# Graph mixing layer with top-two routed experts and a shared expert

A Trainium2 kernel in raw Bass, and a series of changes to it. Each change is traced through the code, then its result is given.

The kernel mixes 16 batches of 512 rows over their adjacency, routes each row to two of eight experts, and adds a shared expert, using fp16 high and low parts for the experts' matmuls. `steps` runs each engine through a five-stage pipeline over 20 steps, with steps 0 to 3 and 14 to 19 unrolled and the middle in `Fori`. The two groups of 10 and 6 batches are counted with `count_own`, PE's `count` and `count_out`, and `make_tables` turns the counts into 47 and 31 expert blocks. Four early shared batches, begun in the last steps, are followed by the 78 expert blocks and the remaining 12 shared batches. Explicit semaphores such as `sh_h`, `sh_split`, `sh_down`, `sh_comb`, `counted` and `tables` order the engines over two-slot SBUF buffers and the eight PSUM banks in `ps`.

## The inputs

The reference program's inputs, by name, type and shape:

~~~text
x: float32 [16, 512, 128]
adj: float32 [16, 512, 512]
L0_gnn_W_t: float32 [128, 128]
L0_gnn_b_t: float32 [128]
L0_gnn_W_h: float32 [128, 128]
L0_gnn_theta: float32 [128, 128]
L0_ffn_Wr: float32 [128, 8]
L0_ffn_W1s: float32 [128, 512]
L0_ffn_b1s: float32 [512]
L0_ffn_W2s: float32 [512, 128]
L0_ffn_b2s: float32 [128]
L0_ffn_W1p: float32 [8, 128, 512]
L0_ffn_b1p: float32 [8, 512]
L0_ffn_W2p: float32 [8, 512, 128]
L0_ffn_b2p: float32 [8, 128]
~~~

## The kernel

This version passes the check below. Parts that the changes do not touch are left out, as marked.

~~~python
from contextlib import ExitStack
import concourse.bass as bass
from concourse import mybir
ALU = mybir.AluOpType
ACT = mybir.ActivationFunctionType
AX = mybir.AxisListType
F32 = mybir.dt.float32
F16 = mybir.dt.float16
I32 = mybir.dt.int32
P = 128
WS = 64.0
BLK = 256
GROUP_BATCHES = (10, 6)
GROUPS = len(GROUP_BATCHES)
RING = 11
AHEAD = 6
EARLY = 4
ADDS_IN_C = 4
BIG = 1.0e30
LN_EPS, DEG_EPS = 1e-5, 1e-6
HET = 5
MIX_HOM, MIX_OUT, MIX_ELU, MIX_X2, MIX_STATS, MIX = 4, 5, 6, 7, 8, 9
R_MASK, R_GAP, R_RANK_READ, R_IDX, ROUTE = 12, 13, 16, 19, 22
def build(nc, x, adj, W_t, b_t, W_h, theta, Wr, W1s, b1s, W2s, b2s, W1p, b1p, W2p, b2p, out):
    NB, S, D = x.shape
    T = S // P
    F = W1s.shape[1]
    FC = F // P
    E = Wr.shape[1]
    assert D == P and S == 512 and F == 512 and E == 8 and NB == sum(GROUP_BATCHES) and NB % 2 == EARLY % 2 == 0
    FIRST = [sum(GROUP_BATCHES[:g]) for g in range(GROUPS + 1)]
    REG = NB * S + BLK
    NBLKS = [(2 * n * S - E) // BLK + E for n in GROUP_BATCHES]
    NBLKS[-1] += sum(NBLKS) % 2
    BLK0 = [sum(NBLKS[:g]) for g in range(GROUPS + 1)]
    NK, MOST = sum(NBLKS), max(NBLKS)
    BG = max(GROUP_BATCHES)
    PADROW = E * REG
    MAXB = BG * S // BLK
    rows = nc.dram_tensor("expert_rows", (PADROW + BLK, 2 * D), F16, kind="Internal").ap()
    ys = [nc.dram_tensor(f"expert_out{g}", (NBLKS[g] * BLK, D), F32, kind="Internal").ap() for g in range(GROUPS)]
    xc_dram = nc.dram_tensor("xn2_t", (NB * P, 2 * S), F16, kind="Internal").ap()
    with ExitStack() as ctx:
        def sb(name, shape, dt=F32):
            return ctx.enter_context(nc.sbuf_tensor(name, shape, dt))
        def sem(name):
            return ctx.enter_context(nc.semaphore(name))
        def sem2(name):
            return [sem(name + "_even"), sem(name + "_odd")]
        ps = ctx.enter_context(nc.psum_tensor("ps", [P, 8, 512], F32))
# ... lines 51 to 164 left out
        COUNTS = 4
        TABLES = 11
        def back(half, par, n):
            q = (par - n) % 2
            h = half + (par - n - q) // 2
            return 2 * h + q, h, q
        def known(b):
            return isinstance(b, int)
        def parts(b):
            return [not (known(b) and not 0 <= b - n < NB) for n in range(5)]
        def steps(eng, body):
            for half in (0, 1):
                body(half)
            with eng.Fori(2, NB // 2 - 1) as half:
                body(half)
            for half in range(NB // 2 - 1, NB // 2 + 2):
                body(half)
        def add_after(n):
            return (n - 5) // 3 if n >= 5 and (n - 5) % 3 == 0 and (n - 5) // 3 < ADDS_IN_C else None
        def adds(i):
            left, periods = NB - ADDS_IN_C, NB - EARLY
            return [ADDS_IN_C + n for n in range(left) if round(n * (periods - 1) / (left - 1)) == i]
        def final_in(i):
            def whole(i):
                added = [b for n in range(i + 1) for b in adds(n)]
                return 0 if i < 0 else min(EARLY + i + 1, ADDS_IN_C + len(added))
            return range(whole(i - 1), whole(i))
        CUTS = {1: (0,), 2: (1, 2), 3: (3, 4), NB - 1: (5,), NB: (6,), NB + 1: (7, 8)}
        def cut_in(step):
            return CUTS.get(step, ()) if known(step) else ()
        def cut_order(n):
            return (n - 1) % (E + 1)
        block = ctx.enter_context(nc.Block())
        @block.sync
        def _(sp):
            def x_load(b, turn, p):
                if not (known(b) and b < 2):
                    sp.wait_ge(xn_done, b - 1)
                sp.dma_start(xin[:, p], x[bass.ds(b, 1)].rearrange("a (t p) d -> p (a t) d", p=P)).then_inc(x_in[p], 16)
            def adj_load(b, turn, p):
# ... lines 205 to 214 left out
            def x2_save(b, turn, p):
                sp.wait_ge(mix, MIX * b + MIX_X2)
                sp.dma_start(x2_all[:, bass.ds(b, 1), :], x2[:, p].rearrange("p t d -> p (t d)")).then_inc(x2_saved[p], 16)
            def xc_save(b, turn, p):
                sp.wait_ge(xc_out, b + 1)
                sp.dma_start(xc_dram[bass.ds(b * P, P), :], xc[:, p].rearrange("p h s -> p (h s)")).then_inc(xc_saved[p], 16)
            def keep_save(b, turn, p):
                sp.wait_ge(route, ROUTE * (b + 1))
                sp.dma_start(keep[:, bass.ds(b, 1), :], kp[:, p]).then_inc(keep_saved[p], 16)
            def body(half):
                for par in range(2):
                    b = back(half, par, 0)[0]
                    s0, s1, s2, s3, s4 = parts(b)
                    ahead = parts(back(half, par, -1)[0])[0]
                    if ahead:
                        x_load(*back(half, par, -1))
                    if s1:
                        residual_load(*back(half, par, 1))
                    if s4:
                        keep_save(*back(half, par, 4))
                    if ahead:
                        adj_load(*back(half, par, -1))
                    if s3:
                        xc_save(*back(half, par, 3))
                    if s2:
                        x2_save(*back(half, par, 2))
                    if known(b):
                        for n in cut_in(b + 1):
                            weights_load(n)
                        if b >= NB:
                            xc_in(b - NB)
# ... lines 246 to 259 left out
            for src, dst in ((W_t, w_gnn[:, 0:D]), (W_h, w_gnn[:, D:2 * D]), (theta, w_gnn[:, 2 * D:3 * D]), (Wr, wr_f[:])):
                sp.dma_start(dst, src).then_inc(const_in, 16)
            sp.dma_start(bt_row[:], b_t.rearrange("(a d) -> a d", a=1)).then_inc(const_in, 16)
            steps(sp, body)
            sp.wait_ge(pad_rows, 1)
            for e in range(E):
                row = sp.value_load(tab_pad[0:1, e:e + 1], min_val=0, max_val=PADROW - BLK)
                sp.dma_start(rows[bass.ds(row, BLK), :].rearrange("(s p) c -> p s c", p=P), zeros16[:]).then_inc(pad_zeroed, 16)
            sp.wait_ge(tables, TABLES * GROUPS + 2)
            sp.wait_ge(pad_zeroed, 16 * E)
            sp.wait_ge(empty_zeroed, 16)
# ... lines 271 to 277 left out
            def block_out(g, n, q):
                sp.wait_ge(y_done, BLK0[g] + n + 1)
                sp.dma_start(ys[g][bass.ds(n * BLK, BLK), :].rearrange("(s p) d -> p s d", p=P), y_sb[:, q]).then_inc(y_saved[q], 16)
# ... lines 281 to 308 left out
        def _(pool):
            pool.memset(zeros16[:], 0.0).then_inc(const_made, 1)
            pool.memset(b1_rows[:], 0.0).then_inc(const_made, 1)
            pool.wait_ge(const_made, 2)
            pool.dma_start(b1_rows[0:E * FC, :], b1p.rearrange("e (c p) -> (e c) p", p=P)).then_inc(bias_in, 16)
            pool.dma_start(b1_rows[E * FC:(E + 1) * FC, :], b1s.rearrange("(c p) -> c p", p=P)).then_inc(bias_in, 16)
            pool.dma_start(b2[:], b2p.rearrange("(a e) d -> a e d", a=1).to_broadcast([P, E, D])).then_inc(bias_in, 16)
            pool.dma_start(b2s_bc[:], b2s.rearrange("(a d) -> a d", a=1).to_broadcast([P, D])).then_inc(bias_in, 16)
            pool.dma_start(rows[PADROW:PADROW + BLK, :].rearrange("(s p) c -> p s c", p=P), zeros16[:]).then_inc(empty_zeroed, 16)
            pool.memset(ident[:], 0.0).then_inc(const_made, 1)
            pool.memset(before[:], 1.0).then_inc(const_made, 1)
            pool.memset(ones16[:], 1.0).then_inc(const_made, 1)
            pool.memset(mhalf[:], -0.5).then_inc(const_made, 1)
            pool.memset(eps[:, :, 0:1], LN_EPS).then_inc(const_made, 1)
# ... lines 323 to 363 left out
            def body(half):
                for par in range(2):
                    s0, s1, s2, s3, s4 = parts(back(half, par, 0)[0])
                    if s4:
                        scatter(half, par)
                    if s0:
                        rsqrt1(half, par)
                    if s2:
                        rsqrt2(half, par)
# ... lines 373 to 459 left out
            def body(half):
                for par in range(2):
                    b = back(half, par, 0)[0]
                    s0, s1, s2, s3, s4 = parts(b)
                    if s4:
                        gap(half, par)
                    if s0:
                        degrees(half, par)
                    if s3:
                        high(half, par)
                    if s1:
                        adj_to_sbuf(half, par, 0)
                        adj_to_sbuf(half, par, 1)
                        xn_to_sbuf(half, par)
                    if s3:
                        xc_to_sbuf(half, par)
                    if known(b) and b == NB + 2:
                        act.wait_ge(b1_out, 1)
                        act.wait_ge(adj_turned, T * NB)
                        shared_gelu(0, 0, True)
                    if s1:
                        adj_to_sbuf(half, par, 2)
                    if s2:
                        elu_floor(half, par)
                    if s1:
                        adj_to_sbuf(half, par, 3)
                    if s2:
                        elu(half, par)
                    if s1:
                        messages(half, par, (0, 1, 2, 3))
                    for n in cut_in(b):
                        cut_high(n)
                    if known(b) and b == 0:
                        act.wait_ge(b1_turned, 1)
                        act.activation(b1[:], ps[:, 6, 0:(E + 1) * FC], ACT.Copy).then_inc(b1_out, 1)
                    if known(b) and b == NB + 3:
                        shared_gelu(1, 1, True)
# ... lines 497 to 533 left out
        def _(dve):
# ... lines 535 to 552 left out
            def low(half, par):
                b, turn, p = back(half, par, 3)
                dve.wait_ge(high_done, b + 1)
                dve.tensor_tensor(xr[:, p, :, 1, :], xn2[:], xr[:, p, :, 0, :], ALU.subtract).then_inc(low_done, 1)
            def first_stats(half, par):
                b, turn, p = back(half, par, 0)
                dve.wait_ge(x_in[p], 16 * (turn + 1))
                for t in range(T):
                    last = dve.bn_stats(stats[:, t], xin[:, p, t])
                last.then_inc(stats1, 1)
            def first_stats_ready(half, par):
                b = back(half, par, 0)[0]
                dve.wait_ge(stats1, 2 * b + 1)
                if not (known(b) and b < 2):
                    dve.wait_ge(eps1, b - 1)
            def first_variances(half, par):
                b, turn, p = back(half, par, 0)
                for t in range(T):
                    last = dve.bn_aggr(mvd[:, p, t, 0:2], stats[:, t])
                last.then_inc(stats1, 1)
# ... lines 573 to 577 left out
            def gate_of(half, par):
                dve.tensor_scalar(gate[:], th[:], 0.5, 0.5, ALU.mult, ALU.add).then_inc(het_done, 1)
            def combine(half, par):
                b, turn, p = back(half, par, 2)
                m = MIX * b
                dve.wait_ge(het_done, HET * (b + 1))
                dve.wait_ge(hom_done, b + 1)
                for t in range(T):
                    dve.scalar_tensor_tensor(out=mix_o[:, t], in0=ps[:, 5, t * D:(t + 1) * D], scalar=rs1[:, p, t, 1:2],
                                             in1=gate[:, t], op0=ALU.mult, op1=ALU.mult).then_inc(mix, 1)
                dve.wait_ge(mix, m + MIX_HOM)
                dve.scalar_tensor_tensor(out=mix_o[:], in0=het[:], scalar=-0.5, in1=mix_o[:], op0=ALU.mult, op1=ALU.add).then_inc(mix, 1)
            def elu_max(half, par):
                b = back(half, par, 2)[0]
# ... lines 592 to 611 left out
            def second_variances(half, par):
# ... lines 613 to 615 left out
                last.then_inc(mix, 1)
            def choose(half, par, s1, s2, s3):
                b, turn, p = back(half, par, 3)
                r = ROUTE * b
                lg = ps[:, 7, 0:T * E].rearrange("p (t e) -> p t e", e=E)
                hot = [kp[:, p, k * T * E:(k + 1) * T * E].rearrange("p (t e) -> p t e", e=E) for k in range(2)]
                def less(logit, top, n):
                    dve.wait_ge(route, r + n)
                    dve.tensor_tensor(r_ne[:], logit, r_top[:, top].unsqueeze(2).to_broadcast([P, T, E]), ALU.is_lt).then_inc(route, 1)
                def candidates(n):
                    dve.wait_ge(route, r + n)
                    dve.scalar_tensor_tensor(out=r_cand[:], in0=r_ne[:], scalar=64.0, in1=iota_e[:], op0=ALU.mult, op1=ALU.add).then_inc(route, 1)
                def least(n):
                    dve.wait_ge(route, r + n)
                    dve.tensor_reduce(r_idx[:], r_cand[:], AX.X, ALU.min).then_inc(route, 1)
                def one_hot(k, n):
                    dve.wait_ge(route, r + n)
                    dve.tensor_tensor(hot[k], iota_e[:], r_idx[:].unsqueeze(2).to_broadcast([P, T, E]), ALU.is_equal).then_inc(route, 1)
                if s3:
                    dve.wait_ge(logits_done, b + 1)
                    if not (known(b) and b < 2):
                        dve.wait_ge(keep_saved[p], 16 * turn)
                    dve.tensor_reduce(r_top[:, 0], lg, AX.X, ALU.max).then_inc(route, 1)
                    less(lg, 0, 1)
                    candidates(2)
# ... lines 641 to 646 left out
                if s3:
                    dve.wait_ge(route, r + 5)
                    dve.scalar_tensor_tensor(out=r_l2[:], in0=hot[0], scalar=-BIG, in1=lg, op0=ALU.mult, op1=ALU.add).then_inc(route, 1)
                if s2:
                    residual(half, par)
                if s1:
                    het_tile(half, par, 1)
                if s3:
                    dve.wait_ge(route, r + 6)
                    dve.tensor_reduce(r_top[:, 1], r_l2[:], AX.X, ALU.max).then_inc(route, 1)
                if s2:
                    second_stats(half, par, (0, 1))
# ... lines 659 to 676 left out
                if s3:
                    dve.wait_ge(route, r + 11)
                    dve.tensor_tensor(r_mask[:, p], hot[0], hot[1], ALU.add).then_inc(route, 1)
                    dve.tensor_tensor(r_gap[:], r_top[:, 1], r_top[:, 0], ALU.subtract).then_inc(route, 1)
                    dve.wait_ge(route, r + 12)
                    dve.tensor_reduce(r_red[:], r_mask[:, p].rearrange("p t e -> p e t"), AX.X, ALU.add).then_inc(route, 1)
                if s1:
                    gate_of(half, par)
# ... lines 685 to 687 left out
            def place(half, par, s1, s3, s4):
                b, turn, p = back(half, par, 4)
                r = ROUTE * b
                hot2 = kp[:, p, 0:2 * T * E].rearrange("p (k j) -> p k j", k=2)
                pos, w = kp[:, p, 64:72], kp[:, p, 72:80]
                if s1:
                    normalise_tile(half, par, 0)
                    normalise_tile(half, par, 1)
                if s4:
                    dve.wait_ge(rank_done, b + 1)
                    dve.tensor_tensor(r_pos[:], ps[:, 7, 64:64 + T * E].rearrange("p (t e) -> p t e", e=E),
                                      reg_base[:].unsqueeze(1).to_broadcast([P, T, E]), ALU.add).then_inc(route, 1)
                if s1:
                    normalise_tile(half, par, 2)
                if s4:
                    dve.wait_ge(route, r + 16)
                    dve.tensor_tensor(r_prod[:].rearrange("p (k t) e -> p k (t e)", k=2), hot2,
                                      r_pos[:].rearrange("p t e -> p (t e)").unsqueeze(1).to_broadcast([P, 2, T * E]), ALU.mult).then_inc(route, 1)
                if s1:
                    normalise_tile(half, par, 3)
                if s4:
                    dve.wait_ge(route, r + 17)
                    dve.tensor_reduce(pos, r_prod[:], AX.X, ALU.add).then_inc(route, 1)
                    if not (known(b) and b < 2):
                        dve.wait_ge(scattered[p], 16 * 2 * T * turn)
                    dve.wait_ge(route, r + R_IDX - 1)
                    dve.tensor_copy(idx[:, p], pos).then_inc(route, 1)
                    if known(b) and b == NB - 1:
                        shared_split(0)
                    dve.wait_ge(gap_exp, b + 1)
                    dve.tensor_scalar(r_sum[:], r_exp[:], 1.0, WS, ALU.add, ALU.mult).then_inc(route, 1)
                    dve.wait_ge(route, r + 20)
                    dve.reciprocal(w[:, 0:T], r_sum[:]).then_inc(route, 1)
                if s3:
                    normalise2_tile(half, par, 0)
                    normalise2_tile(half, par, 1)
                if s4:
                    dve.wait_ge(route, r + 21)
                    dve.tensor_tensor(w[:, T:2 * T], w[:, 0:T], r_exp[:], ALU.mult).then_inc(route, 1)
                if s3:
                    normalise2_tile(half, par, 2)
                    normalise2_tile(half, par, 3)
            def shared_split(b):
                q = b % 2
                dve.wait_ge(sh_h, FC * (b + 1))
                if b >= 2:
                    dve.wait_ge(sh_down, b - 1)
                dve.tensor_tensor(h_lo[:, q], h_sb[:, q], h_hi[:, q], ALU.subtract).then_inc(sh_split, 1)
            def shared_out(b):
                dve.wait_ge(sh_down, b + 1)
                dve.wait_ge(x2_saved[b % 2], 16 * (b // 2 + 1))
                dve.scalar_tensor_tensor(out=x2_all[:, b], in0=ps[:, 4 + b % 2], scalar=1.0 / WS, in1=x2_all[:, b],
                                         op0=ALU.mult, op1=ALU.add).then_inc(sh_comb, 1)
            def cut_low(n):
                e, q = cut_order(n), n % 2
                dve.wait_ge(w_high, n + 1)
                dve.scalar_tensor_tensor(out=w1[:, e, 1, :], in0=w_stage[:, q, 0, :], scalar=WS, in1=w1[:, e, 0, :],
                                         op0=ALU.mult, op1=ALU.subtract)
                dve.scalar_tensor_tensor(out=w2[:, e, :, 1], in0=w_stage[:, q, 1, :].rearrange("p (c d) -> p c d", c=FC), scalar=WS,
                                         in1=w2[:, e, :, 0], op0=ALU.mult, op1=ALU.subtract).then_inc(w_low, 1)
            def count_own(g):
                for q in range(2):
                    dve.wait_ge(keep_saved[q], 16 * ((FIRST[g + 1] + 1 - q) // 2))
                dve.tensor_reduce(t_sum[:, g], keep[:, FIRST[g]:FIRST[g + 1], 0:2 * T * E].rearrange("p b (k e) -> p e b k", e=E), AX.XY, ALU.add).then_inc(counted, 1)
                if g == 0:
                    dve.tensor_copy(t_first[:, 0], reg_base[:])
                    dve.memset(t_ef[:, NK:NK + 4], 0.0)
                dve.wait_ge(counted, COUNTS * g + 1)
                dve.tensor_copy(t_own[:, g], t_sum[:, g]).then_inc(counted, 1)
            def count_out(g):
                dve.wait_ge(count_done, g + 1)
                dve.tensor_copy(t_cnt[:, g], ps[:, 7, 128:128 + E]).then_inc(counted, 1)
                dve.wait_ge(counted, COUNTS * g + 3)
                dve.tensor_tensor(t_first[:, g + 1], t_first[:, g], t_cnt[:, g], ALU.add).then_inc(counted, 1)
            def make_tables(g):
                m = TABLES * g
                own, n = [BLK0[g], BLK0[g + 1]], NBLKS[g]
                t_past, t_eraw, t_used, t_off, t_row, numbers = (t[:, 0:n] for t in (t_past_all, t_eraw_all, t_used_all, t_off_all, t_row_all, blk_iota))
                dve.tensor_tensor(t_cmp[:], cap_iota[:].unsqueeze(1).to_broadcast([P, E, MAXB]),
                                  t_cnt[:, g].unsqueeze(2).to_broadcast([P, E, MAXB]), ALU.is_lt).then_inc(tables, 1)
                dve.wait_ge(tables, m + 1)
                dve.tensor_reduce(t_nblk[:], t_cmp[:], AX.X, ALU.add).then_inc(tables, 1)
                dve.wait_ge(tables, m + 2)
                dve.tensor_tensor(t_low[:], lower[:], t_nblk[:].unsqueeze(1).to_broadcast([P, E, E]), ALU.mult).then_inc(tables, 1)
                dve.wait_ge(tables, m + 3)
                dve.tensor_reduce(t_start[:], t_low[:], AX.X, ALU.add).then_inc(tables, 1)
                dve.wait_ge(tables, m + 4)
                dve.tensor_tensor(t_end[:], t_start[:], t_nblk[:], ALU.add)
                dve.scalar_tensor_tensor(out=t_delta[:, g], in0=t_start[:], scalar=float(BLK), in1=t_first[:, g], op0=ALU.mult, op1=ALU.subtract).then_inc(tables, 1)
                dve.wait_ge(tables, m + 5)
                dve.tensor_tensor(t_past, t_end[:].unsqueeze(1).to_broadcast([P, n, E]),
                                  numbers.unsqueeze(2).to_broadcast([P, n, E]), ALU.is_le).then_inc(tables, 1)
                dve.wait_ge(tables, m + 6)
                dve.tensor_reduce(t_eraw, t_past, AX.X, ALU.add).then_inc(tables, 1)
                dve.wait_ge(tables, m + 7)
                dve.tensor_scalar(t_used, t_eraw, float(E), None, ALU.is_lt)
                dve.tensor_scalar(t_ef[:, own[0]:own[1]], t_eraw, float(E - 1), None, ALU.min)
                dve.tensor_tensor(t_past, t_eraw.unsqueeze(2).to_broadcast([P, n, E]),
                                  iota_e[:, 0, :].unsqueeze(1).to_broadcast([P, n, E]), ALU.is_equal)
                dve.tensor_scalar(t_row, numbers, float(BLK), float(-PADROW), ALU.mult, ALU.add).then_inc(tables, 1)
                dve.wait_ge(tables, m + 8)
                dve.tensor_tensor(t_past, t_past, t_delta[:, g].unsqueeze(1).to_broadcast([P, n, E]), ALU.mult)
                dve.tensor_tensor(t_row, t_row, t_used, ALU.mult).then_inc(tables, 1)
                dve.wait_ge(tables, m + 9)
                dve.tensor_reduce(t_off, t_past, AX.X, ALU.add).then_inc(tables, 1)
                dve.wait_ge(tables, m + 10)
                dve.scalar_tensor_tensor(out=tab_row[:, own[0]:own[1]], in0=t_row, scalar=float(PADROW), in1=t_off,
                                         op0=ALU.add, op1=ALU.subtract).then_inc(tables, 1)
            def body(half):
                for par in range(2):
                    b = back(half, par, 0)[0]
                    s0, s1, s2, s3, s4 = parts(b)
                    place(half, par, s1, s3, s4)
                    if s0:
                        first_stats(half, par)
                        first_stats_ready(half, par)
                    if s3:
                        low(half, par)
                    if s0:
                        first_variances(half, par)
                    if s2:
                        combine(half, par)
                    if known(b) and b == NB + 1:
                        count_out(0)
                    choose(half, par, s1, s2, s3)
                    for n in cut_in(b):
                        cut_low(n)
                    if known(b) and b == NB:
                        count_own(0)
                    if known(b) and b == NB + 2:
                        dve.wait_ge(counted, COUNTS)
                        make_tables(0)
                    if known(b) and b == 0:
                        cut_router_weights()
            def cut_router_weights():
                dve.wait_ge(const_in, 16 * 5)
                dve.wait_ge(bias_in, 16 * 4)
                dve.tensor_scalar(wr16[:, 0], wr_f[:], WS, None, ALU.mult).then_inc(setup_v, 1)
                dve.tensor_tensor(b2[:], b2[:], b2s_bc[:].unsqueeze(1).to_broadcast([P, E, D]), ALU.add).then_inc(setup_v, 1)
                dve.wait_ge(setup_v, 1)
                dve.scalar_tensor_tensor(out=wr16[:, 1], in0=wr_f[:], scalar=WS, in1=wr16[:, 0], op0=ALU.mult, op1=ALU.subtract).then_inc(setup_v, 1)
                dve.wait_ge(setup_v, 3)
                dve.tensor_scalar(b2[:], b2[:], WS, None, ALU.mult).then_inc(setup_v, 1)
            dve.wait_ge(const_in, 16 * 5)
            dve.tensor_copy(bt16[:, 0], bt_row[:]).then_inc(bt_cut, 1)
            dve.wait_ge(bt_cut, 1)
            dve.tensor_tensor(bt16[:, 1], bt_row[:], bt16[:, 0], ALU.subtract).then_inc(bt_cut, 1)
            steps(dve, body)
            def make_indices(g):
                n = GROUP_BATCHES[g]
                y_prod, y_off = y_prod_all[:, 0:n * 2 * T], y_off_all[:, 0:n * 2 * T]
                dve.tensor_tensor(y_prod.rearrange("p (b k) e -> p b k e", b=n),
                                  keep[:, FIRST[g]:FIRST[g + 1], 0:2 * T * E].rearrange("p b (k e) -> p b k e", e=E),
                                  t_delta[:, g].unsqueeze(1).unsqueeze(1).to_broadcast([P, n, 2 * T, E]), ALU.mult).then_inc(indices, 1)
                dve.wait_ge(indices, 3 * g + 1)
                dve.tensor_reduce(y_off, y_prod, AX.X, ALU.add).then_inc(indices, 1)
                dve.wait_ge(indices, 3 * g + 2)
                dve.tensor_tensor(y_idx[:, g, 0:n * 2 * T].rearrange("p (b k) -> p b k", b=n), y_off.rearrange("p (b k) -> p b k", b=n),
                                  keep[:, FIRST[g]:FIRST[g + 1], 64:72], ALU.add).then_inc(indices, 1)
            def add_up(b):
                q, r = b % 2, b % RING
                dve.tensor_copy(wb[:, q], keep[:, b, 72:80]).then_inc(wb_done, 1)
                dve.wait_ge(gathered[r], 16 * 2 * T * (b // RING + 1))
                dve.wait_ge(wb_done, b + 1)
                for k in range(2):
                    if k == 1:
                        dve.wait_ge(sh_add, 2 * T * b + T)
                    for t in range(T):
                        a = x2_all[:, b, t * D:(t + 1) * D]
                        dve.scalar_tensor_tensor(out=a, in0=yg[:, r, k * T + t], scalar=wb[:, q, k * T + t:k * T + t + 1], in1=a,
                                                 op0=ALU.mult, op1=ALU.add).then_inc(sh_add, 1)
            count_own(GROUPS - 1)
            shared_split(1)
            count_out(GROUPS - 1)
            dve.wait_ge(counted, COUNTS * GROUPS)
            dve.tensor_copy(tab_pad[:], t_first[:, GROUPS]).then_inc(pad_rows, 1)
            make_tables(GROUPS - 1)
            shared_out(0)
            dve.tensor_copy(tab_e[:], t_ef[:, 0:NK])
            dve.scalar_tensor_tensor(out=t_pair[:], in0=t_ef[:, 1:NK + 3], scalar=float(E), in1=t_ef[:, 0:NK + 2], op0=ALU.mult, op1=ALU.add).then_inc(tables, 1)
            dve.wait_ge(tables, TABLES * GROUPS + 1)
            dve.scalar_tensor_tensor(out=tab_four[:], in0=t_pair[:, 2:NK + 2], scalar=float(E * E), in1=t_pair[:, 0:NK],
                                     op0=ALU.mult, op1=ALU.add).then_inc(tables, 1)
            for q in range(2):
                dve.wait_ge(x2_saved[q], 16 * NB // 2)
            for b in range(2, EARLY):
                shared_split(b)
                shared_out(b - 1)
            shared_out(EARLY - 1)
            for g in range(GROUPS):
                make_indices(g)
            dve.wait_ge(sh_down, EARLY)
            def split(k, q, first):
                dve.wait_ge(h_done, 2 * (k + 1))
                if not first:
                    dve.wait_ge(down_done, k - 1)
                dve.tensor_copy(h_hi[:, q, :, 0:BLK], h_sb[:, q, :, 0:BLK]).then_inc(split_hi, 1)
                dve.wait_ge(split_hi, k + 1)
                dve.tensor_tensor(h_lo[:, q, :, 0:BLK], h_sb[:, q, :, 0:BLK], h_hi[:, q, :, 0:BLK], ALU.subtract).then_inc(split_done, 1)
            def y_to_sbuf(k, turn, q, first):
                e = dve.value_load(tab_e[0:1, bass.ds(k, 1)], min_val=0, max_val=E - 1)
# ... lines 889 to 891 left out
                o = ps[:, 4 + q].rearrange("p (s h d) -> p s h d", s=2, h=2)
                dve.tensor_tensor(y_half[:, q], o[:, :, 1], b2[:, bass.ds(e, 1), :].to_broadcast([P, 2, D]), ALU.add).then_inc(y_part, 1)
                dve.wait_ge(y_part, k + 1)
                dve.tensor_tensor(y_sb[:, q], o[:, :, 0], y_half[:, q], ALU.add).then_inc(y_done, 1)
# ... lines 896 to 909 left out
            for k in range(BLK0[-2] // 2 * 2, NK):
                split(k, k % 2, False)
                y_to_sbuf(k - 1, (k - 1) // 2, (k - 1) % 2, False)
                if add_after(k - BLK0[-2]) is not None:
                    add_up(add_after(k - BLK0[-2]))
            y_to_sbuf(NK - 1, NK // 2 - 1, 1, False)
            dve.wait_ge(down_done, NK)
            shared_split(EARLY)
            for i in range(NB - EARLY):
                b = EARLY + i
                if b + 1 < NB:
                    shared_split(b + 1)
                last = b == NB - 1
                if last:
                    add_up(b)
                if last or b < ADDS_IN_C + sum(len(adds(n)) for n in range(i)):
                    dve.wait_ge(sh_add, 2 * T * (b + 1))
                shared_out(b)
                for n in () if last else adds(i):
                    if n < b + 1:
                        dve.wait_ge(sh_comb, n + 1)
                    add_up(n)
        @block.tensor
        def _(pe):
            def turn_adj(half, par, n, j):
                b, turn, p = back(half, par, n)
                if j == 0:
                    pe.wait_ge(adj_in[p], 16 * (turn + 1))
                if not (known(b) and b == 0 and j < 2):
                    pe.wait_ge(adj_out, T * b + j - 1)
                for t in range(T):
# ... lines 941 to 961 left out
            def project(half, par, tiles):
                b, turn, p = back(half, par, 1)
                pe.wait_ge(xn_out, b + 1)
                for t in tiles:
# ... lines 966 to 970 left out
                    pe.matmul(ps[:, 3 + t % 2, 0:D], ones16[0:1, :], bt16[:, 0], start=False, stop=False)
                    pe.matmul(ps[:, 3 + t % 2, 0:D], ones16[0:1, :], bt16[:, 1], start=False, stop=True).then_inc(proj_done, 1)
            def logits(half, par):
                b, turn, p = back(half, par, 3)
                pe.wait_ge(xc_out, b + 1)
                if known(b) and b == 0:
                    pe.wait_ge(setup_v, 3)
                else:
                    pe.wait_ge(route, ROUTE * (b - 1) + R_RANK_READ)
# ... lines 980 to 986 left out
            def homophily(half, par):
# ... lines 988 to 996 left out
                last.then_inc(hom_done, 1)
            def count(g):
                pe.wait_ge(counted, COUNTS * g + 2)
                pe.matmul(ps[:, 7, 128:128 + E], ones16[:], t_own[:, g], start=True, stop=True).then_inc(count_done, 1)
            def rank(half, par):
                b, turn, p = back(half, par, 3)
                pe.wait_ge(route, ROUTE * b + R_MASK)
                def o(t):
                    return ps[:, 7, 64 + t * E:64 + T * E]
# ... lines 1006 to 1011 left out
                last.then_inc(rank_done, 1)
            def body(half):
                for par in range(2):
                    b = back(half, par, 0)[0]
                    s0, s1, s2, s3, s4 = parts(b)
                    if s2:
                        homophily(half, par)
                    if s1:
                        turn_xn(half, par)
                    if s3:
                        turn_xc(half, par)
                    if s1:
                        turn_adj(half, par, 1, 2)
                        turn_adj(half, par, 1, 3)
                    if s3:
                        logits(half, par)
                    if known(b) and b == NB + 1:
                        count(0)
                    if s1:
                        project(half, par, (0, 1))
                    if s0:
                        turn_adj(half, par, 0, 0)
                    if s1:
                        project(half, par, (2, 3))
                    if s0:
                        turn_adj(half, par, 0, 1)
                    if s3:
                        rank(half, par)
                    if known(b) and b == 0:
                        pe.wait_ge(bias_in, 16 * 4)
                        pe.transpose(ps[:, 6, 0:P], b1_rows[:], ident[:]).then_inc(b1_turned, 1)
                    if known(b) and b == NB + 1:
                        pe.wait_ge(w_low, 1)
                        shared_up(0, 0, 0, True)
                    if known(b) and b == NB + 2:
                        shared_up(1, 1, 0, False)
            def shared_up(b, q, turn, first):
                pe.wait_ge(xcb_in[q], 16 * (turn + 1))
                for c in range(FC):
                    if not first:
                        pe.wait_ge(sh_h, FC * (b - 1) + c + 1)
                    hi, lo = (w1[:, E, h, c * P:(c + 1) * P] for h in range(2))
                    pe.matmul(ps[:, c], hi, xcb[:, q, 0], start=True, stop=False)
                    pe.matmul(ps[:, c], hi, xcb[:, q, 1], start=False, stop=False)
                    pe.matmul(ps[:, c], lo, xcb[:, q, 0], start=False, stop=True).then_inc(sh_up, 1)
            def shared_down(b, q, first):
                pe.wait_ge(sh_split, b + 1)
                if not first:
                    pe.wait_ge(sh_comb, b - 1)
                for t in range(T):
                    o = ps[:, 4 + q, t * D:(t + 1) * D]
                    for c in range(FC):
                        hh, hl = h_hi[:, q, c, t * P:(t + 1) * P], h_lo[:, q, c, t * P:(t + 1) * P]
                        pe.matmul(o, hh, w2[:, E, c, 0], start=(c == 0), stop=False)
                        pe.matmul(o, hh, w2[:, E, c, 1], start=False, stop=False)
                        last = pe.matmul(o, hl, w2[:, E, c, 0], start=False, stop=(c == FC - 1))
                last.then_inc(sh_down, 1)
            pe.wait_ge(const_made, 12)
            pe.wait_ge(const_in, 16 * 5)
            pe.wait_ge(bt_cut, 2)
            steps(pe, body)
            for b in range(EARLY):
                shared_down(b, b % 2, b < 2)
                if b == 0:
                    count(GROUPS - 1)
                if b + 2 < EARLY:
                    shared_up(b + 2, b % 2, b // 2 + 1, False)
            pe.wait_ge(tables, TABLES * GROUPS + 2)
            pe.wait_ge(w_low, E + 1)
            pe.wait_ge(sh_h, FC * EARLY)
            pe.wait_ge(sh_comb, EARLY)
            def expert(k):
                return pe.value_load(tab_e[0:1, bass.ds(k, 1)], min_val=0, max_val=E - 1)
            def turn_rows(k, turn, q, first):
                pe.wait_ge(rows_in[q], 16 * (turn + 1))
                if not first:
                    pe.wait_ge(xb_out, k - 1)
# ... lines 1089 to 1093 left out
            def up(e, k, q, first):
                pe.wait_ge(xb_out, k + 1)
                if not first:
                    pe.wait_ge(h_done, 2 * (k - 1))
                for c in range(FC):
                    o = ps[:, 2 * q + c // 2, (c % 2) * BLK:(c % 2 + 1) * BLK]
                    hi, lo = (w1[:, bass.ds(e, 1), h, c * P:(c + 1) * P].rearrange("p a f -> p (a f)") for h in range(2))
                    pe.matmul(o, hi, xb[:, q, 0], start=True, stop=False)
                    pe.matmul(o, hi, xb[:, q, 1], start=False, stop=False)
                    last = pe.matmul(o, lo, xb[:, q, 0], start=False, stop=True)
                    if c % 2:
                        last.then_inc(up_done, 1)
            def down(e, k, q, first):
                pe.wait_ge(split_done, k + 1)
                if not first:
                    pe.wait_ge(y_done, k - 1)
                o = ps[:, 4 + q].rearrange("p (s h d) -> p s h d", s=2, h=2)
                for c in range(FC):
                    w = w2[:, bass.ds(e, 1), c].rearrange("p a h d -> p (a h d)")
                    for s in range(BLK // P):
                        pe.matmul(ps[:, 4 + q, 2 * s * D:2 * (s + 1) * D], h_hi[:, q, c, s * P:(s + 1) * P], w,
                                  start=(c == 0 and s == 0), stop=False)
                    for s in range(BLK // P):
                        last = pe.matmul(o[:, s, 0], h_lo[:, q, c, s * P:(s + 1) * P], w[:, 0:D],
                                         start=False, stop=(c == FC - 1 and s == BLK // P - 1))
                last.then_inc(down_done, 1)
# ... lines 1120 to 1126 left out
                turn_rows(k + 4, 2, k, False)
                down(expert(k), k, k, True)
            with pe.Fori(1, NK // 2 - 2) as half:
                four = pe.value_load(tab_four[0:1, bass.ds(2 * half, 1)], min_val=0, max_val=E ** 4 - 1)
                for q in range(2):
                    k = 2 * half + q
                    up(four // E ** (q + 2) % E, k + 2, q, False)
                    turn_rows(k + 4, half + 2, q, False)
                    down(four // E ** q % E, k, q, False)
            for k in range(NK - 4, NK):
                if k + 2 < NK:
                    up(expert(k + 2), k + 2, k % 2, False)
                if k == NK - 1:
                    pe.wait_ge(h_done, 2 * NK)
                    shared_up(EARLY, 0, EARLY // 2, True)
                down(expert(k), k, k % 2, False)
            shared_up(EARLY + 1, 1, EARLY // 2, False)
            pe.wait_ge(y_done, NK)
            with pe.Fori(EARLY // 2, NB // 2 - 1) as half:
                shared_down(2 * half, 0, False)
                shared_up(2 * half + 2, 0, half + 1, False)
                shared_down(2 * half + 1, 1, False)
                shared_up(2 * half + 3, 1, half + 1, False)
            shared_down(NB - 2, 0, False)
            shared_down(NB - 1, 1, False)
_INS = ['x', 'adj', 'L0_gnn_W_t', 'L0_gnn_b_t', 'L0_gnn_W_h', 'L0_gnn_theta', 'L0_ffn_Wr', 'L0_ffn_W1s', 'L0_ffn_b1s',
        'L0_ffn_W2s', 'L0_ffn_b2s', 'L0_ffn_W1p', 'L0_ffn_b1p', 'L0_ffn_W2p', 'L0_ffn_b2p']
_OUTS = [((16, 512, 128), 'float32')]
def kernel(**inputs):
    import numpy as _np
    import concourse.bacc as _bacc
    from concourse import mybir as _mybir
    from concourse.bass_utils import run_bass_kernel_spmd as _run
    nc = _bacc.Bacc("TRN2", target_bir_lowering=False, num_devices=1)
    arrays, args = {}, []
    for name in _INS:
        a = _np.ascontiguousarray(inputs[name])
        arrays[f"in_{name}_dram"] = a
        args.append(nc.dram_tensor(f"in_{name}_dram", a.shape, _mybir.dt.from_np(a.dtype), kind="ExternalInput").ap())
    for i, (shape, dtype) in enumerate(_OUTS):
        dt = _mybir.dt.from_np(_np.dtype(dtype))
        args.append(nc.dram_tensor(f"out_{i}_dram", shape, dt, kind="ExternalOutput").ap())
# ... lines 1169 to 1173 left out
~~~

## The check

Each version is built for the chip and then run in the instruction-level simulator with its race detector on. The run must end, and the outputs must be finite and agree with the reference within bounds. A version can fail by a data race (a PSUM bank conflict among them), a semaphore race, a deadlock, NaN or inf, wrong values, a read of memory that it has not written, or a refusal by the build. The simulator fills memory that was never written with NaN and refuses most reads of bytes that still belong to an earlier tile.

## Change 1, to the kernel above

~~~diff
--- before.py
+++ after.py
@@ -189,7 +189,7 @@
                 added = [b for n in range(i + 1) for b in adds(n)]
                 return 0 if i < 0 else min(EARLY + i + 1, ADDS_IN_C + len(added))
             return range(whole(i - 1), whole(i))
-        CUTS = {1: (0,), 2: (1, 2), 3: (3, 4), NB - 1: (5,), NB: (6,), NB + 1: (7, 8)}
+        CUTS = {2: (0, 1), 3: (2, 3), NB - 1: (4,), NB: (5, 6), NB + 1: (7, 8)}
         def cut_in(step):
             return CUTS.get(step, ()) if known(step) else ()
         def cut_order(n):
~~~

The change redistributes the nine weight cuts over the steps in `CUTS`, so that the first pair is cut at step 2 and later pairs fall on different steps. Two things are to be checked: whether each `w_stage` slot is reloaded only after `cut_high` and `cut_low` have read it, and whether `w_low` still reaches the counts that `shared_up` and the expert phase wait for.

`cut_low` picks its `w_stage` slot with `q = n % 2`, so cut n reuses the slot of cut n - 2. `weights_load(n)`, `cut_high(n)` and `cut_low(n)` take only n, and their waits are left as they were. Steps 2, 3, 15, 16 and 17 are all unrolled, so each engine still issues calls 0 to 8 once, in rising order; only their steps move. SP loads one step ahead through `cut_in(b + 1)`. Loads 2 and 3 are in step 2 with cuts 0 and 1; loads 6, 7 and 8 are in steps 15, 16 and 16 with cuts 4, 5 and 6. Loads 4 and 5 follow cuts 2 and 3 of step 3. A load thus never needs a cut of a later step, and the cuts it needs had their own data loaded a step before, so slot reuse stays in order without a circle.

`cut_low` adds one to `w_low` per cut: 2 + 2 + 1 + 2 + 2 = 9, the count in `pe.wait_ge(w_low, E + 1)`. `cut_order(0)` is 8, which is E, so the first cut is the shared expert's. It falls in step 2, and `pe.wait_ge(w_low, 1)` stands in step 17. Both counts are reached.

Verdict: it passes the check.

Result: the version passed the check.

## Change 2, to the kernel above

~~~diff
--- before.py
+++ after.py
@@ -1136,17 +1136,16 @@
             for k in range(NK - 4, NK):
                 if k + 2 < NK:
                     up(expert(k + 2), k + 2, k % 2, False)
-                if k == NK - 1:
-                    pe.wait_ge(h_done, 2 * NK)
-                    shared_up(EARLY, 0, EARLY // 2, True)
                 down(expert(k), k, k % 2, False)
-            shared_up(EARLY + 1, 1, EARLY // 2, False)
+            pe.wait_ge(h_done, 2 * NK)
             pe.wait_ge(y_done, NK)
+            shared_up(EARLY, 0, EARLY // 2, True)
             with pe.Fori(EARLY // 2, NB // 2 - 1) as half:
+                shared_up(2 * half + 1, 1, half, False)
                 shared_down(2 * half, 0, False)
                 shared_up(2 * half + 2, 0, half + 1, False)
                 shared_down(2 * half + 1, 1, False)
-                shared_up(2 * half + 3, 1, half + 1, False)
+            shared_up(NB - 1, 1, NB // 2 - 1, False)
             shared_down(NB - 2, 0, False)
             shared_down(NB - 1, 1, False)
 _INS = ['x', 'adj', 'L0_gnn_W_t', 'L0_gnn_b_t', 'L0_gnn_W_h', 'L0_gnn_theta', 'L0_ffn_Wr', 'L0_ffn_W1s', 'L0_ffn_b1s',
~~~

The change moves `shared_up(EARLY, ...)` behind the last expert block and its `y_done` wait, and issues each odd batch's `shared_up` just before the preceding even batch's `shared_down`. Two things are to be checked: whether `shared_split` and `shared_down` can always reach their `sh_h` and `sh_split` counts, and whether each `shared_up` keeps its batch order, `xcb_in` turn and free PSUM banks.

Written out, the new PE tail issues up 4, up 5, down 4, up 6, down 5, up 7, and so on to up 15, down 14, down 15. `shared_split(b + 1)` waits for `sh_h` 4(b + 2) and `sh_down` b, which belong to up b + 1 and down b - 1; PE issues both before down b. `shared_down(b)` waits for `sh_split` b + 1 and `sh_comb` b - 1; the vector engine issues `shared_out(b - 2)` before the split of batch b, and of PE's calls both need only ones issued before down b. `pe.wait_ge(y_done, NK)` is met by `y_to_sbuf(NK - 1, ...)`, which precedes `shared_split(EARLY)`. No wait looks forward.

Batches 4 to 15 come once each, in order, and the turns 2, `half`, `half + 1` and 7 always equal b // 2, as `xcb_in[q]` needs. Batch 4 skips the `sh_h` wait, but `h_done` at 156 frees banks 0 to 3, the semaphore by which `up` reuses them. Each later batch waits for `sh_h` chunk c before writing bank c. `y_done` at 78 frees banks 4 and 5 for `shared_down`.

Verdict: it passes the check.

Result: the version passed the check.

## Change 3, to the kernel above

~~~diff
--- before.py
+++ after.py
@@ -856,13 +856,26 @@
                         a = x2_all[:, b, t * D:(t + 1) * D]
                         dve.scalar_tensor_tensor(out=a, in0=yg[:, r, k * T + t], scalar=wb[:, q, k * T + t:k * T + t + 1], in1=a,
                                                  op0=ALU.mult, op1=ALU.add).then_inc(sh_add, 1)
-            count_own(GROUPS - 1)
-            shared_split(1)
-            count_out(GROUPS - 1)
-            dve.wait_ge(counted, COUNTS * GROUPS)
+            for q in range(2):
+                dve.wait_ge(keep_saved[q], 16 * NB // 2)
+            for g in range(GROUPS):
+                last = dve.tensor_reduce(t_sum[:, g], keep[:, FIRST[g]:FIRST[g + 1], 0:2 * T * E].rearrange("p b (k e) -> p e b k", e=E), AX.XY, ALU.add)
+            last.then_inc(counted, 1)
+            dve.tensor_copy(t_first[:, 0], reg_base[:]).then_inc(counted, 1)
+            dve.memset(t_ef[:, NK:NK + 4], 0.0)
+            dve.wait_ge(counted, 2)
+            dve.tensor_copy(t_own[:], t_sum[:]).then_inc(counted, 1)
+            dve.wait_ge(count_done, 1)
+            dve.tensor_copy(t_cnt[:].rearrange("p g e -> p (g e)"), ps[:, 7, 128:128 + GROUPS * E]).then_inc(counted, 1)
+            for g in range(GROUPS):
+                dve.wait_ge(counted, 4 + g)
+                dve.tensor_tensor(t_first[:, g + 1], t_first[:, g], t_cnt[:, g], ALU.add).then_inc(counted, 1)
+            dve.wait_ge(counted, 4 + GROUPS)
             dve.tensor_copy(tab_pad[:], t_first[:, GROUPS]).then_inc(pad_rows, 1)
-            make_tables(GROUPS - 1)
-            shared_out(0)
+            for g in range(GROUPS):
+                make_tables(g)
+                shared_split(1 + g)
+                shared_out(g)
             dve.tensor_copy(tab_e[:], t_ef[:, 0:NK])
             dve.scalar_tensor_tensor(out=t_pair[:], in0=t_ef[:, 1:NK + 3], scalar=float(E), in1=t_ef[:, 0:NK + 2], op0=ALU.mult, op1=ALU.add).then_inc(tables, 1)
             dve.wait_ge(tables, TABLES * GROUPS + 1)
@@ -870,7 +883,7 @@
                                      op0=ALU.mult, op1=ALU.add).then_inc(tables, 1)
             for q in range(2):
                 dve.wait_ge(x2_saved[q], 16 * NB // 2)
-            for b in range(2, EARLY):
+            for b in range(1 + GROUPS, EARLY):
                 shared_split(b)
                 shared_out(b - 1)
             shared_out(EARLY - 1)
~~~

The change replaces the last group's counting and tables after the loop with code that counts all groups together and calls `make_tables` for each group. Two things are to be checked: whether `counted` and `count_done` still pair with PE's `count(g)` so that every `ps` column copied to `t_cnt` is written, and whether `tables` increments match their waits given `make_tables(0)` in the loop.

In the loop `count_own(0)` and `count_out(0)` bring `counted` to 4, and PE's `count(0)` brings `count_done` to 1. The new tail raises `counted` to 5, 6 and 7 with the reductions, `t_first` and `t_own`, and its `dve.wait_ge(counted, 2)` holds nothing back. `dve.wait_ge(count_done, 1)` is already met by group 0's count. The next copy reads `ps[:, 7, 128:128 + GROUPS * E]`, columns 128 to 143. `count(g)` writes `ps[:, 7, 128:128 + E]`, columns 128 to 135, for either group. Columns 136 to 143 have received no count, and the logits and ranks in this bank end at column 95, so the copy into `t_cnt` reads PSUM that was never written.

A second fault is that PE's wait for `counted` 6 is met by the `t_first` copy, ahead of the `t_own` copy. After its `keep_saved` waits the vector engine needs no further signal to reach its read of `ps`.

`make_tables(0)` has already left `tables` at 11. Called again, its waits for 1 to 10 pass in advance and order nothing, and PE's wait for 24 would be met too early. Those calls stand behind the copy, which ends the run first.

Verdict: it reads memory that it has not written, or goes out of bounds.

Result: the version read memory that it had not written, or went out of bounds.

~~~text
RuntimeError: Attempt to read data for psum tensor ps (id: 1) accessed memory that's partially uninitialized
~~~

## Change 4, on top of change 2

~~~diff
--- before.py
+++ after.py
@@ -189,7 +189,7 @@
                 added = [b for n in range(i + 1) for b in adds(n)]
                 return 0 if i < 0 else min(EARLY + i + 1, ADDS_IN_C + len(added))
             return range(whole(i - 1), whole(i))
-        CUTS = {1: (0,), 2: (1, 2), 3: (3, 4), NB - 1: (5,), NB: (6,), NB + 1: (7, 8)}
+        CUTS = {2: (0, 1), 3: (2, 3), NB - 1: (4,), NB: (5, 6), NB + 1: (7, 8)}
         def cut_in(step):
             return CUTS.get(step, ()) if known(step) else ()
         def cut_order(n):
@@ -712,8 +712,6 @@
                         dve.wait_ge(scattered[p], 16 * 2 * T * turn)
                     dve.wait_ge(route, r + R_IDX - 1)
                     dve.tensor_copy(idx[:, p], pos).then_inc(route, 1)
-                    if known(b) and b == NB - 1:
-                        shared_split(0)
                     dve.wait_ge(gap_exp, b + 1)
                     dve.tensor_scalar(r_sum[:], r_exp[:], 1.0, WS, ALU.add, ALU.mult).then_inc(route, 1)
                     dve.wait_ge(route, r + 20)
@@ -814,7 +812,7 @@
                         cut_low(n)
                     if known(b) and b == NB:
                         count_own(0)
-                    if known(b) and b == NB + 2:
+                    if known(b) and b == NB + 1:
                         dve.wait_ge(counted, COUNTS)
                         make_tables(0)
                     if known(b) and b == 0:
@@ -919,13 +917,10 @@
                 b = EARLY + i
                 if b + 1 < NB:
                     shared_split(b + 1)
-                last = b == NB - 1
-                if last:
-                    add_up(b)
-                if last or b < ADDS_IN_C + sum(len(adds(n)) for n in range(i)):
+                if b < ADDS_IN_C + sum(len(adds(n)) for n in range(i)):
                     dve.wait_ge(sh_add, 2 * T * (b + 1))
                 shared_out(b)
-                for n in () if last else adds(i):
+                for n in adds(i):
                     if n < b + 1:
                         dve.wait_ge(sh_comb, n + 1)
                     add_up(n)
~~~

The change shifts the weight cuts in `CUTS`, removes `shared_split(0)` from `place`, runs `make_tables(0)` a step earlier, and drops the special case for the last `add_up`. Two things are to be checked: whether `t_cnt` and `t_first` are complete when `make_tables(0)` reads them, and whether `h_lo` and `sh_split` are supplied for every batch that `shared_down` consumes.

`count_own(0)` in step 16 adds two to `counted`, and `count_out(0)` in step 17 adds two more, the last with `t_first[:, 1]`. `make_tables(0)` now follows in step 17 behind `dve.wait_ge(counted, COUNTS)`, which is 4. It reads `t_cnt[:, 0]` and `t_first[:, 0]`, both written by then. This place holds.

`shared_split(b)` writes `h_lo[:, q]` with `q = b % 2` and adds one to `sh_split`. With the call for batch 0 gone, the first split is `shared_split(1)` in the tail. It waits only for `sh_h` 8, writes `h_lo[:, 1]` and sets `sh_split` to 1. PE's `shared_down(0, 0, True)` waits for exactly `sh_split` 1, so it is released by the wrong batch. Its third matmul takes `hl` from `h_lo[:, 0]`. The next writer of that slot is `shared_split(2)`, which first waits for `sh_down` 1, the end of this same `shared_down(0)`. PE therefore reads a slot that was never filled.

The early splits would also total 3 where `shared_down(3)` waits for 4, but that call comes three batches later.

Verdict: it reads memory that it has not written, or goes out of bounds.

Result: the version read memory that it had not written, or went out of bounds.

~~~text
RuntimeError: Attempt to read data for sbuf tensor h_lo (id: 84) accessed memory that's uninitialized
~~~

## Change 5, on top of change 2

~~~diff
--- before.py
+++ after.py
@@ -189,7 +189,7 @@
                 added = [b for n in range(i + 1) for b in adds(n)]
                 return 0 if i < 0 else min(EARLY + i + 1, ADDS_IN_C + len(added))
             return range(whole(i - 1), whole(i))
-        CUTS = {1: (0,), 2: (1, 2), 3: (3, 4), NB - 1: (5,), NB: (6,), NB + 1: (7, 8)}
+        CUTS = {2: (0, 1), 3: (2, 3), NB - 1: (4,), NB: (5, 6), NB + 1: (7, 8)}
         def cut_in(step):
             return CUTS.get(step, ()) if known(step) else ()
         def cut_order(n):
@@ -814,7 +814,7 @@
                         cut_low(n)
                     if known(b) and b == NB:
                         count_own(0)
-                    if known(b) and b == NB + 2:
+                    if known(b) and b == NB + 1:
                         dve.wait_ge(counted, COUNTS)
                         make_tables(0)
                     if known(b) and b == 0:
@@ -919,13 +919,10 @@
                 b = EARLY + i
                 if b + 1 < NB:
                     shared_split(b + 1)
-                last = b == NB - 1
-                if last:
-                    add_up(b)
-                if last or b < ADDS_IN_C + sum(len(adds(n)) for n in range(i)):
+                if b < ADDS_IN_C + sum(len(adds(n)) for n in range(i)):
                     dve.wait_ge(sh_add, 2 * T * (b + 1))
                 shared_out(b)
-                for n in () if last else adds(i):
+                for n in adds(i):
                     if n < b + 1:
                         dve.wait_ge(sh_comb, n + 1)
                     add_up(n)
~~~

The change shifts the weight cuts in `CUTS`, runs `make_tables(0)` at step `NB + 1`, and lets the last batch's `add_up` follow its `shared_out`. Two things are to be checked: whether `count_out(0)` can finish `t_cnt` and `t_first` before `make_tables(0)` in that step, and whether each `w_stage` slot is fully read by `cut_high` and `cut_low` before its reload.

In step 17 the vector engine issues `count_out(0)`, then `choose`, then the cuts, then `dve.wait_ge(counted, COUNTS)`. `count_own(0)` gave two increments in step 16; `count_out(0)` waits for PE's `count(0)`, copies `t_cnt[:, 0]` for the third and writes `t_first[:, 1]` for the fourth. All four stand earlier in the same stream, so the wait for 4 can be met, and it covers what `make_tables(0)` reads.

`cut_low` takes slot `n % 2`, so cut n reuses the slot of cut n - 2. The three cut calls take only n and are still issued as 0 to 8 once each. Loads 2, 3, 6, 7 and 8 share a step with cuts 0, 1, 4, 5 and 6, whose data came a step earlier; loads 4 and 5 follow cuts of step 3. No reload depends on a later step, and `w_low` still reaches 9.

For batch 15, `adds(11)` is `[15]`, so `add_up(15)` waits for `sh_comb` 16 after `shared_out(15)`. The two updates of `x2_all` stay ordered, as they already are for batches 4 to 14, and `final_in(11)` counts the batch whole with both.

Verdict: it passes the check.

Result: the version passed the check.
